# A change to a kernel

A Trainium2 kernel in Tile for eight cores. Each change is traced through the code before it is run; then its result is given, and at the end why.

## The inputs

From the reference program:

~~~python
kernel_name = 'mk_adj_resnorm_d2_adj_r2_885b19'
~~~

The reference program's inputs, by name, type and shape, before any split over the cores:

~~~text
x: bfloat16 [16, 512, 128]
adj: bfloat16 [16, 512, 512]
L0_gnn_w_se: bfloat16 [3, 128]
L0_gnn_b_se: bfloat16 [3]
L0_gnn_conv1_w: bfloat16 [128, 128, 1]
L0_gnn_bn1_g: bfloat16 [128]
L0_gnn_bn1_b: bfloat16 [128]
L0_gnn_bn1_m: bfloat16 [128]
L0_gnn_bn1_v: bfloat16 [128]
L0_gnn_conv2_w: bfloat16 [128, 128, 17]
L0_gnn_bn2_g: bfloat16 [128]
L0_gnn_bn2_b: bfloat16 [128]
L0_gnn_bn2_m: bfloat16 [128]
L0_gnn_bn2_v: bfloat16 [128]
L0_gnn_w_msg: bfloat16 [128, 128]
L0_gnn_b_msg: bfloat16 [128]
L0_gnn_w_ih: bfloat16 [384, 256]
L0_gnn_b_ih: bfloat16 [384]
L0_gnn_w_hh: bfloat16 [384, 128]
L0_gnn_b_hh: bfloat16 [384]
L1_gnn_W1: bfloat16 [5, 128, 256]
L1_gnn_b1: bfloat16 [5, 256]
L1_gnn_W2: bfloat16 [5, 256, 128]
L1_gnn_b2: bfloat16 [5, 128]
L1_gnn_fusion_w: bfloat16 [5]
~~~

## The kernel

This version passes the check below. Parts that the changes do not touch are left out, as marked.

~~~python
import numpy as np
import ml_dtypes
from concourse import bass, mybir
from concourse.libnrt import (
    PhysicalAddress,
    get_dma_mask_from_physical,
    logical_to_physical_core_id,
)
F32 = mybir.dt.float32
F32R = mybir.dt.float32r
BF16 = mybir.dt.bfloat16
ACT = mybir.ActivationFunctionType
ALU = mybir.AluOpType
AX = mybir.AxisListType
EPS = 1e-5
GROUPS = [
# ... lines 17 to 22 left out
ROWS = [(k, g, n) for k, idx in enumerate(GROUPS) for g in range(2) for n in idx]
NR = len(ROWS)
SPANS = []
for _k in range(5):
    _c = [i for i, r in enumerate(ROWS) if r[0] == _k]
# ... lines 28 to 30 left out
    return {"x": (axes, None, None), "adj": (axes, None, None)}
NN = 26
def _bf16_consts():
# ... lines 34 to 67 stand in the diff
    out = outs[0]
    (etab, eo), (ltab, lo) = _bf16_consts()
    edram = nc.inline_tensor(etab, name="etab")
    ldram = nc.inline_tensor(ltab, name="ltab")
    P = "L0_gnn_"
    Q = "L1_gnn_"
    PE = mybir.EngineType.PE
    with (
        tc.sbuf_pool(name="w", bufs=1) as wp,
        tc.sbuf_pool(name="work", bufs=2) as sp,
        tc.psum_pool(name="ps", bufs=8) as pp,
    ):
        def psum(dtype=F32, shape=None):
            return pp.tile(shape or [128, 512], dtype, tag="ps", name="ps")
        def psbf(shape=None):
            return psum(BF16, shape or [128, 1024])
        def row(ap):
# ... lines 85 to 94 stand in the diff
        x_sb = wt("x_sb", [128, 2, 2, 2, 128])
        est = wt("est", [128, etab.shape[1]])
        lst = wt("lst", [128, ltab.shape[1]])
        K = {n: est[:, a:b] for n, (a, b) in eo.items()}
        K |= {n: lst[:, a:b] for n, (a, b) in lo.items()}
        ident = K["ident"]
        c1w_n = wt("c1w_n", [128, 128])
# ... lines 102 to 112 stand in the diff
        bmsg = wt("bmsg", [128, 128])
# ... lines 114 to 121 stand in the diff
        c1T = wt("c1T", [128, 128])
        vecA = wt("vecA", [128, 4], F32)
# ... lines 124 to 130 stand in the diff
        Rt = [wt(f"R{g}", [128, 512], F32R) for g in range(2)]
        c2T = wt("c2T", [128, 17, 128])
# ... lines 133 to 136 left out
        def load_adj(b, g):
            nc.sync.dma_start(
                out=adj_sb[:, b, g], in_=ins["adj"].rearrange("g (b t p) m -> g b p t m", b=2, t=2)[g, b]
            )
        def cols(b, gs=slice(0, 2)):
            return xT[:, gs, b * 256 : b * 256 + 256]
        wps = None
        def dummy(n):
            for _ in range(n):
                nc.tensor.matmul(wps[:], warm[:, 0:128], warm[:], start=True, stop=True)
        def mix(*seqs):
            main, *rest = seqs
            for _ in main:
                for r in rest:
                    next(r, None)
        def drain(*seqs):
            for s in seqs:
                for _ in s:
# ... lines 155 to 161 stand in the diff
            nc.vector.tensor_tensor(dst[:, 1:2], dst[:, 0:1], src[:, 2:3], ALU.mult)
# ... lines 163 to 175 stand in the diff
                for mp in range(2):
                    ps = psum()
                    for i in range(2):
                        mt = 2 * mp + i
                        nc.tensor.matmul(
                            ps[:, i * 256 : i * 256 + 256], Lt[g][:, mt * 128 : mt * 128 + 128],
                            Rt[g][:, b * 256 : b * 256 + 256], start=True, stop=True,
                        )
                    e = sp.tile([128, 512], BF16, name="e", bufs=4)
                    nc.scalar.activation(e[:], ps[:], ACT.Exp)
                    pa = psbf([128, 512])
                    for i in range(2):
                        mt = 2 * mp + i
                        for t in range(2):
                            o = i * 256 + t * 128
                            nc.tensor.transpose(
                                pa[:, o : o + 128], adj_sb[:, b, g, t, mt * 128 : mt * 128 + 128], ident
                            )
                    nc.vector.tensor_tensor(
                        AT[b][g][:, 2 * mp : 2 * mp + 2, :].rearrange("p i n -> p (i n)"), e[:], pa[:], ALU.mult
# ... lines 196 to 216 stand in the diff
            ps = psum()
            for i, g in enumerate(gs):
                for mt in range(4):
                    nc.tensor.matmul(
                        ps[:, i * 256 : i * 256 + 256], msg[g][:, mt, :], AT[b][g][:, mt, :],
                        start=mt == 0, stop=mt == 3,
                    )
                if i < ng - 1:
                    yield
            xn = sp.tile([128, ng, 256], BF16, name=f"xn{ng}")
            nc.scalar.copy(xn[:].rearrange("p g n -> p (g n)"), ps[:, : ng * 256])
            yield xn
        def gru_mm(b, gs):
            g0, ng = gs[0], len(gs)
            sl = slice(g0, g0 + ng)
            if ng == 2:
# ... lines 233 to 250 stand in the diff
                mm("z", 4, xn[:], False, True)
            mm("n", 5, xn[:], False, True)
            if ng == 2:
                mm("z", 4, xn[:], False, True)
            yield pg
        def gates_wide(b, pg):
            t = {n: sp.tile([128, 512], BF16, name=n) for n in ("tr", "tz", "gh", "tn", "q", "d")}
            q2 = sp.tile([128, 512], F32, name="q2")
            nc.scalar.activation(t["gh"][:], pg["h"], ACT.Identity, bias=hb[:, 2:3], scale=0.5)
            nc.scalar.activation(t["tr"][:], pg["r"], ACT.Tanh, bias=hb[:, 0:1], scale=0.5)
            yield
            nc.vector.scalar_tensor_tensor(t["q"][:], t["tr"][:], 1.0, t["gh"][:], ALU.add, ALU.mult)
            nc.vector.tensor_tensor(q2[:], pg["n"], t["q"][:], ALU.add)
            nc.scalar.activation(t["tz"][:], pg["z"], ACT.Tanh, bias=hb[:, 1:2], scale=0.5)
            yield
            nc.scalar.activation(t["tn"][:], q2[:], ACT.Tanh, bias=b_in)
            yield
            nc.vector.tensor_tensor(
                t["d"][:].rearrange("p (g n) -> p g n", g=2), cols(b),
                t["tn"][:].rearrange("p (g n) -> p g n", g=2), ALU.subtract,
            )
            w = sp.tile([128, 2, 256], BF16, name="w")
            nc.vector.scalar_tensor_tensor(
                w[:].rearrange("p g n -> p (g n)"), t["tz"][:], -1.0, t["d"][:], ALU.add, ALU.mult
            )
            gru_out[b, 0] = [(w, "c1")]
            yield
        def gates_half(b, pg, gh, g):
            t = {n: sp.tile([128, 256], BF16, name=f"{n}h") for n in ("tr", "tz", "tn", "q", "c")}
            q2 = sp.tile([128, 256], F32, name="q2h")
# ... lines 281 to 293 stand in the diff
            yield
        gru_out = {}
        def rows(b, gs, dst):
            terms = gru_out[b, gs[0]]
            ng = len(gs)
            py = psum()
            for i, g in enumerate(gs):
                for j in range(2):
                    o = (i * 2 + j) * 128
                    nc.tensor.matmul(py[:, o : o + 128], cols(b)[:, g, j:256:2], K["c4"], start=True, stop=False)
                    for ti, (t, c) in enumerate(terms):
                        nc.tensor.matmul(
                            py[:, o : o + 128], t[:, i, j:256:2], K[c], start=False, stop=ti == len(terms) - 1
                        )
                yield
# ... lines 309 to 319 stand in the diff
            yield
            nc.vector.tensor_tensor(
                dst, py[:, : n * 128].rearrange("p (t d) -> p t d", t=n),
                rstd[:].unsqueeze(2).to_broadcast([128, n, 128]), ALU.mult,
            )
            yield
# ... lines 326 to 461 stand in the diff
        corner = out.rearrange("(r g) n d -> g n r d", g=2)
# ... lines 463 to 473 stand in the diff
        flat = {2: "p d -> p d", 3: "p j d -> p (j d)", 4: "p g j d -> p (g j d)"}
        POOL, SP = mybir.EngineType.Pool, mybir.EngineType.SP
        def store_own(ci):
            for dst, s in own[ci]:
                nc.sync.dma_start(out=dst, in_=s)
        def cores(arm):
            rank = arm.logical % 8
            base = arm.logical - rank
            phys = [logical_to_physical_core_id(base + r, arm.node_id_4, trn_type="TRN2") for r in range(8)]
            incs = [bin(get_dma_mask_from_physical(p, phys[0])).count("1") for p in phys]
            return rank, phys, incs
        def send(cc, ci):
            rcv, ob = pairs[ci]
            for arm in tc.SwitchCoreId([POOL]):
                rank, phys, _ = cores(arm)
                if rank == 0:
                    if ci == 0:
                        cc.wait_entry_barrier(synchronizes=shared)
                    continue
                pa = PhysicalAddress.from_phys(phys[0], node_id=arm.node_id_4)
                o = ob[:]
                d = rcv[:, rank]
                o = o.rearrange(flat[len(o.shape)]) if len(o.shape) > 2 else o
                d = d.rearrange(flat[len(d.shape)]) if len(d.shape) > 2 else d
                cc.remote_dma(
# ... lines 499 to 514 stand in the diff
        with tc.manual_schedule(engines={PE, mybir.EngineType.Activation, mybir.EngineType.DVE, POOL, SP}):
            wps = psum()
            nc.vector.memset(warm[:], 0.0)
            def vec(eng, tile_, i, n, k=1):
                eng.dma_start(out=tile_[i : i + k, :], in_=ins[P + n].rearrange("(a d) -> a d", a=k))
            for g in range(2):
                nc.sync.dma_start(
# ... lines 522 to 552 stand in the diff
            vec(nc.sync, vB, 2, "bn2_m")
            vec(nc.sync, vB, 3, "bn2_v")
            nc.sync.dma_start(out=lst[:], in_=ldram[:, :])
            load_adj(1, 0)
# ... lines 557 to 564 stand in the diff
                for b in range(2):
                    for j in range(2):
                        nc.tensor.matmul(
                            pt[:, b * 256 + j : b * 256 + 256 : 2], x_sb[:, g, b, j, :], ident, start=True, stop=True
                        )
                (nc.vector.tensor_copy if g == 0 else nc.scalar.copy)(xT[:, g], pt[:])
            sm, sm1 = psbf(), psbf()
            nc.tensor.transpose(sm1[:, 0:4], vA[:], ident[0:4, 0:4])
            nc.vector.tensor_copy(vecA[:], sm1[:, 0:4])
# ... lines 574 to 592 stand in the diff
                    nc.tensor.transpose(pt[:, k * 128 : (k + 1) * 128], cw[:, :, k0 + k], ident)
# ... lines 594 to 603 stand in the diff
                yield
                for g in range(2):
                    ps = psum()
                    nc.tensor.matmul(
                        ps[:].rearrange("p (t d) -> p t d", t=4), ones[:, 0:128],
# ... lines 609 to 611 left out
                    for t in range(4):
                        sl = ps[:, t * 128 : (t + 1) * 128]
                        nc.tensor.matmul(
                            sl, xT[:, g, t * 128 : (t + 1) * 128], wmsgT[:], start=False, stop=True,
                            skip_group_check=True,
                        )
# ... lines 618 to 628 stand in the diff
            def gru_weights():
                blocks = [wih_n[:, j, 0:128] for j in range(3)] + [wih_n[:, j, 128:256] for j in range(3)]
                blocks += [whh_n[:, j, :] for j in range(3)]
                for b0 in (0, 6):
                    bl_ = blocks[b0 : b0 + 6]
                    pt = psbf()
                    for j, s in enumerate(bl_):
                        nc.tensor.transpose(pt[:, j * 128 : (j + 1) * 128], s, ident)
                    nc.vector.tensor_copy(
# ... lines 638 to 660 stand in the diff
            run(sim0)
            run(cv0)
# ... lines 663 to 761 stand in the diff
~~~

## The check

Each version is built for the chip and then run in the instruction-level simulator with its race detector on. The run must end, and the outputs must be finite and agree with the reference within bounds. A version can fail by a data race, a semaphore race, a deadlock, NaN or inf, wrong values, a read of memory that it has not written, or a refusal by the build. The simulator fills memory that was never written with NaN and refuses most reads of bytes that still belong to an earlier tile. Tile gives a tile its slot at its first write; tiles of one tag take their slots in the order in which the code first writes them, while other ready work may be reordered; a deadlock over slots is found when the kernel is built. The race detector takes semaphore waits and drains, with what follows from them, as order. Queue order serves between TensorE's matmuls and transposes, except in the row-tile case below; on another engine it does not order a compute instruction's write after an earlier compute instruction's read, whatever the distance. It also counts as data races, when nothing orders them, two engines on one PSUM bank and 32-partition quadrant, reads included; two matmuls from different row tiles of one tiling mode into one bank and quadrant; and two Pool instructions in which different Q7 cores both read or both write the same 16 partitions, the cores being counted from each operand's start partition. A wait on an engine's compute instruction covers its earlier compute instructions. Most reads of SBUF or PSUM bytes last written under another tensor's name are refused, padding included.

## Change 1, to the kernel above

~~~diff
--- before.py
+++ after.py
@@ -34,34 +34,27 @@
     ident = np.eye(128, dtype=np.float32)
     center = ident - 1.0 / 128.0
     spread = np.zeros((128, 128), np.float32)
-    crow = np.zeros((128, 128), np.float32)
+    ccol = np.zeros((128, 2), np.float32)
     for i in range(3):
         spread[i, [i, 3 + i, 64 + i, 70 + i]] = 1.0
         spread[i, [35 + i, 102 + i]] = -1.0
-    crow[0, 0:9] = [0, 0, 0, 0, 0, 0, 1, 1, 1]
-    crow[0, 32:41] = [2, 2, 2, 0, 0, 0, 1, 1, 1]
-    crow[0, 64:73] = [0, 0, 0, 1, 1, 1, 0, 0, 0]
-    crow[0, 96:105] = [1, 1, 1, 1, 1, 1, 0, 0, 0]
-    sel = np.zeros((128, NR), np.float32)
-    for c, (_, g, n) in enumerate(ROWS):
-        sel[g * 32 + n, c] = 1.0
-    selT = np.zeros((128, 64), np.float32)
-    selT[:NR] = sel[:64].T
-    ind = np.zeros((128, NR), np.float32)
-    for c, (k, _, _) in enumerate(ROWS):
+    ccol[0:9, 0] = [0, 0, 0, 0, 0, 0, 1, 1, 1]
+    ccol[32:41, 0] = [2, 2, 2, 0, 0, 0, 1, 1, 1]
+    ccol[64:73, 0] = [0, 0, 0, 1, 1, 1, 0, 0, 0]
+    ccol[96:105, 0] = [1, 1, 1, 1, 1, 1, 0, 0, 0]
+    sel = np.zeros((128, 128), np.float32)
+    ind = np.zeros((128, 128), np.float32)
+    for c, (k, g, n) in enumerate(ROWS):
+        sel[g * 64 + n, c] = 1.0
         ind[k, c] = 1.0
-    indT = np.zeros((128, 8), np.float32)
-    indT[:NR, :5] = ind[:5].T
-    same = np.zeros((128, NR), np.float32)
-    same[:NR] = ind[:5].T @ ind[:5]
     def table(**parts):
         offs, at = {}, 0
         for name, a in parts.items():
             offs[name] = (at, at + a.shape[1])
             at += a.shape[1]
         return np.concatenate(list(parts.values()), axis=1).astype(ml_dtypes.bfloat16), offs
-    early = table(ident=ident, spread=spread, crow=crow)
-    late = table(c1=center, c4=4.0 * center, cn=-center, sel=sel, selT=selT, ind=ind, indT=indT, same=same)
+    early = table(ident=ident, spread=spread, ccol=ccol)
+    late = table(c1=center, c4=4.0 * center, cn=-center, sel=sel, selT=sel.T, ind=ind, indT=ind.T[:, :8], same=ind.T @ ind)
     return early, late
 def kernel(tc, ins, outs):
     nc = tc.nc
@@ -85,10 +78,10 @@
             return ap.rearrange("(a d) -> a d", a=1)
         rcv0 = wp.tile([128, 8, 4, 128], BF16, name="rcv0")
         rcv1 = [wp.tile([128, 8, 2, 128], BF16, name=f"rcv1{g}") for g in range(2)]
-        rcvc = wp.tile([64, 8, 128], BF16, name="rcvc")
+        rcvc = wp.tile([128, 8, 128], BF16, name="rcvc")
         ob0 = wp.tile([128, 2, 2, 128], BF16, name="ob0")
         ob1 = [wp.tile([128, 2, 128], BF16, name=f"ob1{g}") for g in range(2)]
-        oc = wp.tile([64, 128], BF16, name="oc")
+        oc = wp.tile([128, 128], BF16, name="oc")
         def wt(name, shape, dtype=BF16):
             return wp.tile(shape, dtype, name=name)
         warm = wt("warm", [128, 512])
@@ -102,11 +95,12 @@
         mhalf = wt("mhalf", [128, 8], F32)
         tiny = wt("tiny", [1, 2], F32)
         vA = wt("vA", [4, 128])
-        vB = wt("vB", [10, 128])
+        vB = wt("vB", [128, 128])
+        ccol = wt("ccol", [128, 2], F32)
         wse_n = wt("wse_n", [128, 128])
         hpad = wt("hpad", [128, 2, 528])
         ones = wt("ones", [128, 512])
-        ablk = wt("ablk", [64, 64])
+        ablk = wt("ablk", [128, 128])
         cw = wt("cw", [128, 128, 17])
         adj_sb = wt("adj_sb", [128, 2, 2, 2, 512])
         wmsg_n = wt("wmsg_n", [128, 128])
@@ -114,8 +108,8 @@
         wih_n = wt("wih_n", [128, 3, 256])
         whh_n = wt("whh_n", [128, 3, 128])
         fw = wt("fw", [128, 5])
-        b1 = wt("b1", [5, 256])
-        b2 = wt("b2", [5, 128])
+        b1 = wt("b1", [128, 256])
+        b2 = wt("b2", [128, 128])
         w1 = wt("w1", [128, 5, 256])
         w2 = wt("w2", [128, 5, 2, 128])
         xT = wt("xT", [128, 2, 512])
@@ -124,7 +118,7 @@
         vecB = wt("vecB", [128, 10], F32)
         bn1 = wt("bn1", [128, 2], F32)
         bn2 = wt("bn2", [128, 2], F32)
-        hb = wt("hb", [128, 3], F32)
+        hb = wt("hb", [128, 4], F32)
         b_in = vecB[:, 6:7]
         wq = wt("wq", [128, 128])
         Lt = [wt(f"L{g}", [128, 512], F32R) for g in range(2)]
@@ -155,7 +149,7 @@
                     pass
         def rsqrt(dst, src, eps):
             p, n = src.shape
-            nc.vector.tensor_scalar(dst, src, eps, None, ALU.add)
+            nc.gpsimd.tensor_scalar(dst, src, eps, None, ALU.add)
             nc.gpsimd.tensor_tensor(dst, dst, mhalf[0:p, 0:n], ALU.pow)
         def bn_rest(dst, src):
             nc.vector.tensor_tensor(dst[:, 0:1], dst[:, 0:1], src[:, 0:1], ALU.mult)
@@ -163,13 +157,14 @@
             nc.vector.tensor_tensor(dst[:, 1:2], src[:, 1:2], dst[:, 1:2], ALU.subtract)
         def lr_steps(g):
             ps = psum()
-            nc.tensor.matmul(ps[:], K["crow"], ones[:], start=True, stop=False)
-            nc.tensor.matmul(ps[:], wq[:], xT[:, g], start=False, stop=True)
+            nc.tensor.matmul(ps[:], wq[:], xT[:, g], start=True, stop=True)
             yield
             for i, dst in ((0, Lt[g]), (64, Rt[g])):
                 f = sp.tile([9, 512], F32, name="f", bufs=3)
-                nc.scalar.copy(f[:], ps[i : i + 9, :])
-                nc.vector.tensor_tensor(dst[0:9, :], ps[i + 32 : i + 41, :], f[:], ALU.mult)
+                nc.scalar.activation(f[:], ps[i : i + 9, :], ACT.Identity, bias=ccol[i : i + 9, 0:1])
+                nc.vector.scalar_tensor_tensor(
+                    dst[0:9, :], ps[i + 32 : i + 41, :], ccol[i + 32 : i + 41, 0:1], f[:], ALU.add, ALU.mult
+                )
             yield
         def similar(b):
             for g in range(2):
@@ -196,21 +191,20 @@
                     )
                     yield
         xconv = {}
-        def conv(b):
+        def conv(b, gs):
+            ng = len(gs)
+            sl = slice(gs[0], gs[0] + ng)
             ps = psum()
+            pv = ps[:, : ng * 256].rearrange("p (g n) -> p g n", g=ng)
             for k in range(17):
                 s = b * 256 + k
-                nc.tensor.matmul(ps[:], c2T[:, k, :], hpad[:, :, s : s + 256], start=k == 0, stop=k == 16)
+                nc.tensor.matmul(pv, c2T[:, k, :], hpad[:, sl, s : s + 256], start=k == 0, stop=k == 16)
                 if k < 16:
                     yield
-            xconv[b] = sp.tile([128, 2, 256], BF16, name="xconv")
-            cpre = sp.tile([128, 2, 256], BF16, name="cpre")
-            for gs in ([slice(0, 2)] if b == 0 else [slice(0, 1), slice(1, 2)]):
-                nc.vector.scalar_tensor_tensor(
-                    cpre[:, gs], ps[:].rearrange("p (g n) -> p g n", g=2)[:, gs],
-                    bn2[:, 0:1], cols(b, gs), ALU.mult, ALU.add,
-                )
-                nc.vector.tensor_scalar(xconv[b][:, gs], cpre[:, gs], bn2[:, 1:2], 0.0, ALU.add, ALU.max)
+            xc = xconv[b, gs[0]] = sp.tile([128, ng, 256], BF16, name=f"xconv{ng}")
+            cpre = sp.tile([128, ng, 256], BF16, name=f"cpre{ng}")
+            nc.vector.scalar_tensor_tensor(cpre[:], pv, bn2[:, 0:1], cols(b, sl), ALU.mult, ALU.add)
+            nc.vector.tensor_scalar(xc[:], cpre[:], bn2[:, 1:2], 0.0, ALU.add, ALU.max)
             yield
         def nmp(b, gs):
             ng = len(gs)
@@ -233,18 +227,18 @@
                 pg = {n: psum()[:] for n in "hrzn"}
             else:
                 pa, pb = psum(), psum()
-                pg = {"r": pa[:, 0:256], "z": pa[:, 256:512], "n": pb[:, 0:256], "h": gh_ps[:, g0 * 256 : g0 * 256 + 256]}
+                pg = {"h": pa[:, 0:256], "r": pa[:, 256:512], "z": pb[:, 0:256], "n": pb[:, 256:512]}
             def mm(n, i, r, start, stop):
                 nc.tensor.matmul(pg[n], gT[:, i, :], r, start=start, stop=stop, skip_group_check=ng == 1)
             xb = cols(b, sl)
-            mm("h", 8, xb, ng == 2 or g0 == 0, True)
-            mm("r", 6, xb, True, False)
-            mm("z", 7, xb, ng == 2, False)
-            yield
-            xc = xconv[b][:, sl]
+            mm("h", 8, xb, True, True)
+            mm("r", 6, xb, ng == 2, False)
+            mm("z", 7, xb, True, False)
+            yield pg
+            xc = xconv[b, g0][:]
             mm("r", 0, xc, False, False)
             mm("z", 1, xc, False, False)
-            mm("n", 2, xc, True, False)
+            mm("n", 2, xc, ng == 2, False)
             xn = yield
             mm("r", 3, xn[:], False, True)
             if ng == 1:
@@ -281,13 +275,13 @@
             u, v = (sp.tile([128, 1, 256], BF16, name=n) for n in ("u", "v"))
             nc.scalar.activation(t["tr"][:], pg["r"], ACT.Tanh, bias=hb[:, 0:1], scale=0.5)
             nc.vector.scalar_tensor_tensor(t["q"][:], t["tr"][:], 1.0, gh, ALU.add, ALU.mult)
-            yield
-            nc.scalar.activation(t["tz"][:], pg["z"], ACT.Tanh, bias=hb[:, 1:2], scale=0.5)
+            nc.scalar.activation(t["tz"][:], pg["z"], ACT.Tanh, bias=hb[:, 3:4], scale=-0.5)
+            yield
             nc.vector.tensor_tensor(q2[:], pg["n"], t["q"][:], ALU.add)
             yield
-            nc.vector.tensor_scalar(t["c"][:], t["tz"][:], -1.0, 1.0, ALU.mult, ALU.add)
+            nc.scalar.activation(t["tn"][:], q2[:], ACT.Tanh, bias=b_in)
+            nc.vector.tensor_scalar(t["c"][:], t["tz"][:], 1.0, None, ALU.add)
             nc.gpsimd.tensor_tensor(u[:, 0], t["c"][:], cols(b)[:, g], ALU.mult)
-            nc.scalar.activation(t["tn"][:], q2[:], ACT.Tanh, bias=b_in)
             yield
             nc.vector.tensor_tensor(v[:, 0], t["c"][:], t["tn"][:], ALU.mult)
             gru_out[b, g] = [(u, "cn"), (v, "c1")]
@@ -309,11 +303,17 @@
             n = 2 * ng
             ss = sp.tile([128, n], F32, name=f"ss{ng}")
             for t in range(n):
-                junk = sp.tile([128, 128], BF16, name="junk")
-                nc.scalar.activation(
-                    junk[:], py[:, t * 128 : (t + 1) * 128], ACT.Square,
-                    scale=float(np.sqrt((1.0 + EPS) / 128.0)), accum_out=ss[:, t : t + 1],
-                )
+                junk = sp.tile([128, 128], BF16, name="junk", bufs=4)
+                yt = py[:, t * 128 : (t + 1) * 128]
+                if t % 2 and ng == 1:
+                    nc.vector.scalar_tensor_tensor(
+                        junk[:], yt, (1.0 + EPS) / 128.0, yt, ALU.mult, ALU.mult, accum_out=ss[:, t : t + 1]
+                    )
+                else:
+                    nc.scalar.activation(
+                        junk[:], yt, ACT.Square, scale=float(np.sqrt((1.0 + EPS) / 128.0)),
+                        accum_out=ss[:, t : t + 1],
+                    )
             yield
             rstd = sp.tile([128, n], F32, name=f"rstd{ng}")
             rsqrt(rstd[:], ss[:], 4.0 * EPS * EPS)
@@ -326,136 +326,125 @@
         L1 = {}
         def operators():
             for g in range(2):
-                nc.gpsimd.tensor_copy(ablk[g * 32 : g * 32 + 32, g * 32 : g * 32 + 32], adj_sb[0:32, 0, g, 0, 0:32])
-            yield
-            sel = K["sel"][0:64, :]
+                nc.gpsimd.tensor_copy(ablk[g * 64 : g * 64 + 32, g * 64 : g * 64 + 32], adj_sb[0:32, 0, g, 0, 0:32])
+            yield
             va = psum()
-            nc.tensor.matmul(va[0:64, 0:NR], ablk[:], sel, start=True, stop=False)
-            nc.tensor.matmul(va[0:64, 0:NR], ident[0:64, 0:64], sel, start=False, stop=True)
-            nc.tensor.matmul(va[0:NR, 256:261], ones[:, 0:NR], fw[:], start=True, stop=True)
-            v_sb = wt("v_sb", [64, NR])
-            nc.vector.tensor_copy(v_sb[:], va[0:64, 0:NR])
-            fx = wt("fx", [NR, 4], F32)
-            fe = wt("fe", [NR, 5], F32)
-            fo = wt("fo", [NR, 5], F32)
-            fps = va[0:NR, 256:261]
+            nc.tensor.matmul(va[:, 0:128], ablk[:], K["sel"], start=True, stop=False)
+            nc.tensor.matmul(va[:, 0:128], ident, K["sel"], start=False, stop=True)
+            nc.tensor.matmul(va[:, 256:261], ones[:, 0:128], fw[:], start=True, stop=True)
+            v_sb = wt("v_sb", [128, 128])
+            nc.vector.tensor_copy(v_sb[:], va[:, 0:128])
+            fx = wt("fx", [128, 4], F32)
+            fe = wt("fe", [128, 5], F32)
+            fo = wt("fo", [128, 5], F32)
+            fps = va[:, 256:261]
             nc.vector.tensor_reduce(fx[:, 0:1], fps, AX.X, ALU.max)
             nc.vector.tensor_scalar(fx[:, 1:2], fx[:, 0:1], -1.0, None, ALU.mult)
             yield
             am = psum()
-            nc.tensor.matmul(am[0:NR, 0:NR], v_sb[:], sel, start=True, stop=True)
+            nc.tensor.matmul(am[:, 0:128], v_sb[:], K["sel"], start=True, stop=True)
             nc.scalar.activation(fe[:], fps, ACT.Exp, bias=fx[:, 1:2], accum_out=fx[:, 2:3])
-            am_sb = wt("am_sb", [NR, NR], F32)
-            deg = wt("deg", [NR, 4], F32)
+            am_sb = wt("am_sb", [128, 128], F32)
+            deg = wt("deg", [128, 4], F32)
             nc.vector.scalar_tensor_tensor(
-                am_sb[:], am[0:NR, 0:NR], 1.0, K["same"][0:NR, :], ALU.mult, ALU.mult, accum_out=deg[:, 0:1]
+                am_sb[:], am[:, 0:128], 1.0, K["same"], ALU.mult, ALU.mult, accum_out=deg[:, 0:1]
             )
             nc.vector.tensor_scalar(deg[:, 1:2], deg[:, 0:1], 0.0, None, ALU.is_equal)
-            nc.vector.tensor_tensor(deg[:, 2:3], deg[:, 0:1], deg[:, 1:2], ALU.add)
-            nc.gpsimd.tensor_tensor(deg[:, 2:3], deg[:, 2:3], mhalf[0:NR, 0:1], ALU.pow)
-            yield
-            indTf = wt("indTf", [NR, 5], F32)
-            nc.vector.tensor_copy(indTf[:], K["indT"][0:NR, 0:5])
+            nc.gpsimd.tensor_tensor(deg[:, 2:3], deg[:, 0:1], deg[:, 1:2], ALU.add)
+            nc.gpsimd.tensor_tensor(deg[:, 2:3], deg[:, 2:3], mhalf[:, 0:1], ALU.pow)
+            yield
+            indTf = wt("indTf", [128, 5], F32)
+            nc.vector.tensor_copy(indTf[:], K["indT"][:, 0:5])
             nc.vector.scalar_tensor_tensor(fo[:], fe[:], 1.0, indTf[:], ALU.mult, ALU.mult, accum_out=fx[:, 3:4])
-            nw = wt("nw", [NR, 1], F32)
+            nw = wt("nw", [128, 1], F32)
             nc.vector.reciprocal(nw[:], fx[:, 2:3])
             nc.vector.tensor_tensor(nw[:], nw[:], fx[:, 3:4], ALU.mult)
-            sc = wt("sc", [NR, 64])
-            nc.vector.tensor_scalar(sc[:], K["selT"][0:NR, :], nw[:], None, ALU.mult)
+            sc = wt("sc", [128, 128])
+            nc.vector.tensor_scalar(sc[:], K["selT"], nw[:], None, ALU.mult)
             yield
             nc.vector.tensor_tensor(deg[:, 3:4], deg[:, 2:3], deg[:, 1:2], ALU.subtract)
             dinv = deg[:, 3:4]
-            xm = wt("xm", [NR, NR])
+            xm = wt("xm", [128, 128])
             nc.vector.tensor_scalar(xm[:], am_sb[:], dinv, None, ALU.mult)
             yield
             nt = psbf()
-            nc.tensor.transpose(nt[0:NR, 0:NR], xm[:], ident[0:NR, 0:NR])
-            naT = wt("naT", [NR, NR])
-            nc.vector.tensor_scalar(naT[:], nt[0:NR, 0:NR], dinv, None, ALU.mult)
+            nc.tensor.transpose(nt[:, 0:128], xm[:], ident)
+            naT = wt("naT", [128, 128])
+            nc.vector.tensor_scalar(naT[:], nt[:, 0:128], dinv, None, ALU.mult)
             yield
             nas_ps = psum()
-            nc.tensor.matmul(nas_ps[0:64, 0:NR], K["selT"][0:NR, :], naT[:], start=True, stop=True)
-            nas = wt("nas", [64, NR])
-            nc.vector.tensor_copy(nas[:], nas_ps[0:64, 0:NR])
-            nag = wt("nag", [NR, 5, NR])
+            nc.tensor.matmul(nas_ps[:, 0:128], K["selT"], naT[:], start=True, stop=True)
+            nas = wt("nas", [128, 128])
+            nc.vector.tensor_copy(nas[:], nas_ps[:, 0:128])
+            nag = wt("nag", [128, 5, 128])
             for k in range(5):
                 nc.gpsimd.tensor_scalar(nag[:, k, :], naT[:], indTf[:, k : k + 1], None, ALU.mult)
             L1.update(nas=nas, nag=nag, sc=sc)
             yield
         def layer1():
             ((w, _),) = gru_out[0, 0]
-            ind5 = K["ind"][0:5, :]
             py = psum()
-            for g in range(2):
-                sl = py[g * 32 : g * 32 + 32, 0:128]
-                nc.tensor.matmul(sl, xT[:, g, 0:32], K["c4"], start=True, stop=False)
-                nc.tensor.matmul(sl, w[:, g, 0:32], K["c1"], start=False, stop=True)
-            hs = wt("hs", [64, 2], F32)
-            hj = wt("hj", [64, 128])
+            nc.tensor.matmul(py[:, 0:128], xT[:, :, 0:64], K["c4"], start=True, stop=False)
+            nc.tensor.matmul(py[:, 0:128], w[:, :, 0:64], K["c1"], start=False, stop=True)
+            hs = wt("hs", [128, 2], F32)
+            hj = wt("hj", [128, 128])
             nc.scalar.activation(
-                hj[:], py[0:64, 0:128], ACT.Square, scale=float(np.sqrt(1.0 / 128.0)), accum_out=hs[:, 0:1]
+                hj[:], py[:, 0:128], ACT.Square, scale=float(np.sqrt(1.0 / 128.0)), accum_out=hs[:, 0:1]
             )
-            yield
             rsqrt(hs[:, 1:2], hs[:, 0:1], 4.0 * EPS)
             yield
-            h = wt("h", [64, 128])
-            nc.vector.tensor_scalar(h[:], py[0:64, 0:128], hs[:, 1:2], None, ALU.mult)
+            h = wt("h", [128, 128])
+            nc.vector.tensor_scalar(h[:], py[:, 0:128], hs[:, 1:2], None, ALU.mult)
             yield
             ag = psum()
-            nc.tensor.matmul(ag[:, 0:NR], h[:], L1["nas"][:], start=True, stop=True)
-            agT = wt("agT", [128, NR])
-            nc.vector.tensor_copy(agT[:], ag[:, 0:NR])
+            nc.tensor.matmul(ag[:, 0:128], h[:], L1["nas"][:], start=True, stop=True)
+            agT = wt("agT", [128, 128])
+            nc.vector.tensor_copy(agT[:], ag[:, 0:128])
             o1 = psum()
             b1v = b1[:].rearrange("k (p h) -> k h p", h=2)
             w1v = w1[:].rearrange("d k (p h) -> d k h p", h=2)
             for hf in range(2):
                 nc.tensor.matmul(
-                    o1[:, hf * NR : hf * NR + NR], b1v[:, hf, :], ind5,
+                    o1[:, hf * 128 : hf * 128 + 128], b1v[:, hf, :], K["ind"],
                     start=hf == 0, stop=False, skip_group_check=True,
                 )
-            yield
             yield
             for hf in range(2):
                 for k, (a, b) in enumerate(SPANS):
                     nc.tensor.matmul(
-                        o1[:, hf * NR + a : hf * NR + b], w1v[:, k, hf, :], agT[:, a:b],
+                        o1[:, hf * 128 + a : hf * 128 + b], w1v[:, k, hf, :], agT[:, a:b],
                         start=False, stop=True, skip_group_check=True,
                     )
-            o1T = wt("o1T", [128, 2, NR])
-            nc.scalar.activation(o1T[:].rearrange("p h c -> p (h c)"), o1[:, 0 : 2 * NR], ACT.Relu)
-            yield
+            o1T = wt("o1T", [128, 2, 128])
+            nc.scalar.activation(o1T[:].rearrange("p h c -> p (h c)"), o1[:, 0:256], ACT.Relu)
             yield
             s2a = psum()
             s2b = psum()
-            s2 = wt("s2", [NR, 5, 128])
+            s2 = wt("s2", [128, 5, 128])
             for hf in range(2):
-                nc.tensor.matmul(s2a[0:NR, :], o1T[:, hf, :], w2[:, 0:4, hf, :], start=hf == 0, stop=hf == 1)
-            nc.vector.tensor_copy(s2[:, 0:2, :].rearrange("p k e -> p (k e)"), s2a[0:NR, 0:256])
-            nc.scalar.copy(s2[:, 2:4, :].rearrange("p k e -> p (k e)"), s2a[0:NR, 256:512])
+                nc.tensor.matmul(s2a[:], o1T[:, hf, :], w2[:, 0:4, hf, :], start=hf == 0, stop=hf == 1)
             for hf in range(2):
-                nc.tensor.matmul(s2b[0:NR, 0:128], o1T[:, hf, :], w2[:, 4, hf, :], start=hf == 0, stop=hf == 1)
-            nc.vector.tensor_copy(s2[:, 4, :], s2b[0:NR, 0:128])
-            yield
+                nc.tensor.matmul(s2b[:, 0:128], o1T[:, hf, :], w2[:, 4, hf, :], start=hf == 0, stop=hf == 1)
+            nc.scalar.copy(s2[:, 0:4, :].rearrange("p k e -> p (k e)"), s2a[:])
+            nc.vector.tensor_copy(s2[:, 4, :], s2b[:, 0:128])
             yield
             o2 = psum()
-            nc.tensor.matmul(o2[0:NR, 0:128], ind5, b2[:], start=True, stop=False)
-            for k in range(5):
-                nc.tensor.matmul(o2[0:NR, 0:128], L1["nag"][:, k, :], s2[:, k, :], start=False, stop=k == 4)
-            o2s = wt("o2s", [NR, 128])
-            nc.scalar.activation(o2s[:], o2[0:NR, 0:128], ACT.Relu)
-            yield
+            nc.tensor.matmul(o2[:, 0:128], K["ind"], b2[:], start=True, stop=False)
+            for k in (4, 0, 1, 2, 3):
+                nc.tensor.matmul(o2[:, 0:128], L1["nag"][:, k, :], s2[:, k, :], start=False, stop=k == 3)
+            o2s = wt("o2s", [128, 128])
+            nc.scalar.activation(o2s[:], o2[:, 0:128], ACT.Relu)
             yield
             fu = psum()
-            nc.tensor.matmul(fu[0:64, 0:128], ident[0:64, 0:64], h[:], start=True, stop=False)
-            nc.tensor.matmul(fu[0:64, 0:128], L1["sc"][:], o2s[:], start=False, stop=True)
-            st = wt("st", [64, 6], F32)
-            mv = wt("mv", [64, 3], F32)
-            nc.vector.bn_stats(st[:], fu[0:64, 0:128])
+            nc.tensor.matmul(fu[:, 0:128], ident, h[:], start=True, stop=False)
+            nc.tensor.matmul(fu[:, 0:128], L1["sc"][:], o2s[:], start=False, stop=True)
+            st = wt("st", [128, 6], F32)
+            mv = wt("mv", [128, 3], F32)
+            nc.vector.bn_stats(st[:], fu[:, 0:128])
             nc.vector.bn_aggr(mv[:, 0:2], st[:])
             rsqrt(mv[:, 2:3], mv[:, 1:2], EPS)
             yield
-            yield
-            nc.vector.tensor_scalar(oc[:], fu[0:64, 0:128], mv[:, 0:1], mv[:, 2:3], ALU.subtract, ALU.mult)
+            nc.vector.tensor_scalar(oc[:], fu[:, 0:128], mv[:, 0:1], mv[:, 2:3], ALU.subtract, ALU.mult)
             yield
         def ov(b):
             return out.rearrange("g (b p j) d -> b p g (j d)", b=2, j=2)[b]
@@ -463,11 +452,11 @@
         half = ov(1).rearrange("p (r g) e -> g p r e", g=2)
         own = [
             [(ov(0)[13:128, 0:2], ob0[13:128].rearrange("p g j d -> p g (j d)"))],
-            [(out[g, 0:NN], oc[g * 32 : g * 32 + NN]) for g in range(2)],
+            [(out[g, 0:NN], oc[g * 64 : g * 64 + NN]) for g in range(2)],
         ] + [[(ov(1)[:, g], ob1[g][:].rearrange("p j d -> p (j d)"))] for g in range(2)]
         theirs = [
             [(ov(0)[13:128, 2:16], rcv0[13:128, 1:8].rearrange("p r (g j) d -> p (r g) (j d)", g=2))],
-            [(corner[g, 0:NN, 1:8], rcvc[g * 32 : g * 32 + NN, 1:8]) for g in range(2)],
+            [(corner[g, 0:NN, 1:8], rcvc[g * 64 : g * 64 + NN, 1:8]) for g in range(2)],
         ] + [[(half[g][:, 1:8], rcv1[g][:, 1:8].rearrange("p r j d -> p r (j d)"))] for g in range(2)]
         pairs = [(rcv0, ob0), (rcvc, oc), (rcv1[0], ob1[0]), (rcv1[1], ob1[1])]
         shared = [r[:] for r, _ in pairs]
@@ -499,16 +488,19 @@
                     d, o, remote_sem=cc.sems[ci], local_sem=cc.sems[4 + ci], pid=pa.pnc, routing_id=pa.rid,
                     dma_engine_mask=get_dma_mask_from_physical(phys[rank], phys[0]),
                 )
-        def receive(cc, cis):
+        def receive(cc, ci):
+            rcv = pairs[ci][0]
             for arm in tc.SwitchCoreId([POOL, SP]):
                 rank, phys, incs = cores(arm)
-                for ci in cis:
-                    rcv, ob = pairs[ci]
-                    if rank == 0:
-                        cc.wait_inc(cc.sems[ci], sum(incs[1:]), acquire=[rcv[:]])
-                        for dst, s in theirs[ci]:
-                            nc.sync.dma_start(out=dst, in_=s)
-                    else:
+                if rank == 0:
+                    cc.wait_inc(cc.sems[ci], sum(incs[1:]), acquire=[rcv[:]])
+                    for dst, s in theirs[ci]:
+                        nc.sync.dma_start(out=dst, in_=s)
+        def sent(cc):
+            for arm in tc.SwitchCoreId([POOL]):
+                rank, phys, incs = cores(arm)
+                if rank != 0:
+                    for ci, (_, ob) in enumerate(pairs):
                         cc.wait_inc(
                             cc.sems[4 + ci], incs[rank], acquire_for_writing=[ob[:]], block_collective=True
                         )
@@ -522,31 +514,32 @@
                     out=x_sb[:, g].rearrange("p b j d -> p b (j d)"),
                     in_=ins["x"].rearrange("g (b p j) d -> g p b (j d)", b=2, j=2)[g],
                 )
+            nc.gpsimd.memset(wse_n[:], 0.0)
             nc.scalar.dma_start(out=est[:], in_=edram[:, :])
             nc.sync.dma_start(out=c1w_n[:], in_=ins[P + "conv1_w"].rearrange("o i k -> o (i k)"))
             vec(nc.scalar, vA, 1, "bn1_b")
+            nc.scalar.dma_start(out=wse_n[0:3, :], in_=ins[P + "w_se"][:, :])
             vec(nc.gpsimd, vA, 3, "bn1_v")
             vec(nc.gpsimd, vA, 2, "bn1_m")
             vec(nc.gpsimd, vA, 0, "bn1_g")
-            nc.gpsimd.memset(wse_n[:], 0.0)
-            nc.gpsimd.dma_start(out=wse_n[0:3, :], in_=ins[P + "w_se"][:, :])
             for a in (0, 64):
                 nc.sync.dma_start(out=cw[:, a : a + 64, :], in_=ins[P + "conv2_w"][:, a : a + 64, :])
             nc.gpsimd.memset(mhalf[:], -0.5)
-            nc.scalar.activation(tiny[:, 1:2], mhalf[0:1, 0:1], ACT.Exp)
+            nc.gpsimd.memset(tiny[:], 0.0)
+            nc.scalar.activation(tiny[:, 1:2], tiny[:, 0:1], ACT.Exp)
             nc.vector.memset(ones[:], 1.0)
             nc.vector.memset(hpad[:, :, 0:8], 0.0)
             nc.vector.memset(hpad[:, :, 520:528], 0.0)
             for t in (Lt[0], Rt[0], Lt[1], Rt[1]):
                 nc.vector.memset(t[:].bitcast(F32), 0.0)
             nc.gpsimd.memset(bmsg[:], 0.0)
+            nc.gpsimd.memset(vB[:], 0.0)
             nc.gpsimd.memset(fw[:], 0.0)
-            nc.gpsimd.memset(ablk[:], 0.0)
             nc.gpsimd.dma_start(out=bmsg[0:1, :], in_=row(ins[P + "b_msg"]))
+            vec(nc.gpsimd, vB, 0, "bn2_g")
             load_adj(0, 0)
             nc.sync.dma_start(out=wmsg_n[:], in_=ins[P + "w_msg"][:, :])
             load_adj(0, 1)
-            vec(nc.gpsimd, vB, 0, "bn2_g")
             nc.sync.dma_start(out=wih_n[:], in_=ins[P + "w_ih"].rearrange("(j o) i -> o j i", j=3))
             nc.sync.dma_start(out=whh_n[:], in_=ins[P + "w_hh"].rearrange("(j o) i -> o j i", j=3))
             vec(nc.sync, vB, 1, "bn2_b")
@@ -557,8 +550,6 @@
             load_adj(1, 1)
             nc.sync.dma_start(out=w1[:], in_=ins[Q + "W1"].rearrange("g d e -> d g e"))
             nc.sync.dma_start(out=w2[:], in_=ins[Q + "W2"].rearrange("g (p h) e -> p g h e", h=2))
-            nc.sync.dma_start(out=b1[:], in_=ins[Q + "b1"][:, :])
-            nc.sync.dma_start(out=b2[:], in_=ins[Q + "b2"][:, :])
             dummy(5)
             for g in range(2):
                 pt = psum()
@@ -574,19 +565,24 @@
             rsqrt(bn1[:, 0:1], vecA[:, 3:4], EPS)
             nc.tensor.transpose(sm[:, 0:128], c1w_n[:], ident)
             nc.vector.tensor_copy(c1T[:], sm[:, 0:128])
+            wqp = psum()
+            nc.tensor.matmul(wqp[:, 0:128], wse_n[:], K["spread"], start=True, stop=True)
             dummy(1)
             cps = [psum() for _ in range(2)]
             for g in range(2):
                 nc.tensor.matmul(cps[g][:], c1T[:], xT[:, g], start=True, stop=True)
-            wqp = psum()
-            nc.tensor.matmul(wqp[:, 0:128], wse_n[:], K["spread"], start=True, stop=True)
             nc.vector.tensor_copy(wq[:], wqp[:, 0:128])
+            nc.vector.tensor_copy(ccol[:], K["ccol"])
+            bn_rest(bn1, vecA)
+            def hidden(a, b):
+                for g in range(2):
+                    nc.scalar.activation(
+                        hpad[:, g, 8 + a : 8 + b], cps[g][:, a:b], ACT.Relu, bias=bn1[:, 1:2], scale=bn1[:, 0:1]
+                    )
+            hidden(0, 264)
             lr = [lr_steps(g) for g in range(2)]
             next(lr[0])
-            bn_rest(bn1, vecA)
-            for g in range(2):
-                nc.scalar.activation(hpad[:, g, 8:520], cps[g][:], ACT.Relu, bias=bn1[:, 1:2], scale=bn1[:, 0:1])
-            dummy(1)
+            next(lr[1])
             for k0, kn in ((0, 6), (6, 6), (12, 5)):
                 pt = psbf()
                 for k in range(kn):
@@ -594,10 +590,13 @@
                 nc.vector.tensor_copy(
                     c2T[:, k0 : k0 + kn, :].rearrange("p k o -> p (k o)"), pt[:, : kn * 128]
                 )
-            next(lr[1])
             vec(nc.gpsimd, vB, 4, "b_ih", 3)
             vec(nc.gpsimd, vB, 7, "b_hh", 3)
             nc.gpsimd.dma_start(out=fw[0:1, :], in_=row(ins[Q + "fusion_w"]))
+            for t in (ablk, b1, b2):
+                nc.gpsimd.memset(t[:], 0.0)
+            nc.sync.dma_start(out=b1[0:5, :], in_=ins[Q + "b1"][:, :])
+            nc.sync.dma_start(out=b2[0:5, :], in_=ins[Q + "b2"][:, :])
             def msgs():
                 nc.tensor.transpose(sm[:, 256:384], wmsg_n[:], ident)
                 nc.vector.tensor_copy(wmsgT[:], sm[:, 256:384])
@@ -618,11 +617,12 @@
                     nc.scalar.activation(msg[g][:].rearrange("p t d -> p (t d)"), ps[:], ACT.Relu)
                     yield
             def biases():
-                nc.tensor.transpose(sm[:, 384:394], vB[:], ident[0:10, 0:10])
+                nc.tensor.transpose(sm[:, 384:512], vB[:], ident)
                 nc.vector.tensor_copy(vecB[:], sm[:, 384:394])
                 rsqrt(bn2[:, 0:1], vecB[:, 3:4], EPS)
-                nc.vector.tensor_scalar(hb[:], vecB[:, 7:10], 0.5, None, ALU.mult)
+                nc.vector.tensor_scalar(hb[:, 0:3], vecB[:, 7:10], 0.5, None, ALU.mult)
                 nc.vector.scalar_tensor_tensor(hb[:, 0:2], vecB[:, 4:6], 0.5, hb[:, 0:2], ALU.mult, ALU.add)
+                nc.vector.tensor_scalar(hb[:, 3:4], hb[:, 1:2], -1.0, None, ALU.mult)
                 yield
                 bn_rest(bn2, vecB)
                 yield
@@ -638,23 +638,22 @@
                         gT[:, b0 : b0 + len(bl_), :].rearrange("p k o -> p (k o)"), pt[:, : len(bl_) * 128]
                     )
                     yield
-            cv0 = conv(0)
+            cv0 = conv(0, [0, 1])
             ops, sim0, gw, bi, ms = operators(), similar(0), gru_weights(), biases(), msgs()
             gm = gru_mm(0, [0, 1])
             def run(gen, n=1):
                 for _ in range(n):
                     r = next(gen)
                 return r
-            run(ms)
+            run(cv0, 3)
             run(lr[0])
-            run(cv0, 2)
-            run(ms)
-            run(cv0)
             run(ms)
             run(cv0, 2)
+            run(ms, 2)
             run(lr[1])
             run(cv0, 2)
             run(sim0)
+            run(ops)
             run(cv0)
             run(gw)
             run(cv0)
@@ -663,99 +662,98 @@
             run(gw)
             run(cv0)
             run(sim0)
+            run(ops)
             run(cv0)
             run(bi)
             run(cv0)
             run(sim0)
+            run(ops)
             run(cv0)
             run(bi)
-            run(cv0, 3)
+            hidden(264, 512)
+            run(cv0)
+            run(ops)
+            run(cv0)
             run(gm)
+            run(cv0)
             run(ops)
             nm = nmp(0, [0, 1])
             run(nm)
             run(ops)
             xn = run(nm)
+            run(ops)
             with tc.collective(replica_groups=[list(range(8))], shared_outs=shared, sems=8) as cc:
                 run(gm)
                 pg = gm.send(xn)
-                gt, sim1, cv1 = gates_wide(0, pg), similar(1), conv(1)
+                gt, sim1, cv1 = gates_wide(0, pg), similar(1), [conv(1, [g]) for g in range(2)]
+                gmh = [gru_mm(1, [g]) for g in range(2)]
                 run(gt, 2)
+                run(sim1, 2)
+                run(gt, 2)
+                run(cv1[0], 9)
                 run(sim1)
-                run(ops)
-                run(cv1, 2)
-                run(gt, 2)
-                run(cv1, 1)
+                run(cv1[0], 8)
                 run(sim1)
-                run(ops, 2)
-                run(cv1, 1)
-                run(sim1)
-                run(cv1, 1)
-                run(ops)
-                run(sim1)
-                run(cv1, 1)
+                def head(g):
+                    p = run(gmh[g])
+                    ghh = sp.tile([128, 256], BF16, name="ghh")
+                    nc.scalar.activation(ghh[:], p["h"], ACT.Identity, bias=hb[:, 2:3], scale=0.5)
+                    return ghh
+                gh0 = head(0)
                 rw, l1 = rows(0, [0, 1], ob0[:].rearrange("p g j d -> p (g j) d")), layer1()
                 run(l1)
+                xn0 = run(nmp(1, [0]))
                 run(rw, 2)
+                run(gmh[0])
+                run(rw)
+                pg0 = gmh[0].send(xn0)
                 run(l1)
-                run(rw, 2)
-                run(ops)
-                run(cv1, 2)
+                g0 = gates_half(1, pg0, gh0[:], 0)
+                run(cv1[1], 2)
+                run(g0)
                 run(l1)
-                run(cv1, 2)
+                run(rw)
+                run(g0)
+                run(cv1[1], 3)
                 run(l1)
-                run(cv1, 1)
+                run(g0)
                 run(rw)
                 store_own(0)
                 send(cc, 0)
-                run(l1)
-                run(cv1, 2)
-                run(l1)
-                run(cv1, 2)
-                run(l1)
-                while next(cv1, 1) != 1:
-                    pass
-                gh_ps = psum()
-                gm0, gm1 = gru_mm(1, [0]), gru_mm(1, [1])
-                run(gm0)
-                run(gm1)
-                ghh = sp.tile([128, 2, 256], BF16, name="ghh")
-                nc.scalar.activation(
-                    ghh[:].rearrange("p g n -> p (g n)"), gh_ps[:], ACT.Identity, bias=hb[:, 2:3], scale=0.5
-                )
-                xn0 = run(nmp(1, [0]))
-                next(l1, None)
-                xn1 = run(nmp(1, [1]))
-                run(gm0)
-                pg0 = gm0.send(xn0)
-                g0 = gates_half(1, pg0, ghh[:, 0], 0)
-                run(g0)
-                next(l1, None)
-                run(gm1)
-                pg1 = gm1.send(xn1)
-                g1 = gates_half(1, pg1, ghh[:, 1], 1)
-                run(g0)
-                run(g1)
-                run(g0)
-                run(g1)
+                receive(cc, 0)
+                run(cv1[1], 4)
                 run(g0)
                 rw0 = rows(1, [0], ob1[0][:])
+                run(l1)
+                run(cv1[1], 4)
                 run(rw0)
+                run(cv1[1], 2)
+                run(rw0)
+                run(l1)
+                run(cv1[1], 2)
+                gh1 = head(1)
+                xn1 = run(nmp(1, [1]))
+                run(rw0)
+                run(gmh[1])
+                pg1 = gmh[1].send(xn1)
+                run(l1)
+                run(rw0)
+                store_own(2)
+                send(cc, 2)
+                receive(cc, 2)
+                g1 = gates_half(1, pg1, gh1[:], 1)
                 run(g1)
-                run(rw0)
+                run(g1, 2)
+                drain(l1)
                 run(g1)
                 rw1 = rows(1, [1], ob1[1][:])
+                run(rw1, 2)
                 run(rw1)
-                run(rw0)
-                run(rw1)
-                drain(l1)
                 store_own(1)
                 send(cc, 1)
-                drain(rw0)
-                store_own(2)
-                receive(cc, [0, 1])
-                send(cc, 2)
+                receive(cc, 1)
                 drain(rw1)
                 store_own(3)
                 send(cc, 3)
-                receive(cc, [2, 3])
+                receive(cc, 3)
+                sent(cc)
~~~

### Trace

1. The hunks in order.
 - Tables: `crow` becomes `ccol` [128,2]; `sel`, `selT`, `ind`, `same` go to 128 columns, with group stride 64.
 - Tiles: `rcvc`, `oc`, `ablk`, `vB`, `b1`, `b2` grow to 128 partitions; `ccol` (F32) is new; `hb` gets a fourth column.
 - `rsqrt`: the add moves from VectorE to Pool.
 - `lr_steps`: the constant-row matmul goes, and `ccol` enters as ACT bias and as DVE scalar.
 - `conv` takes `gs`, with `xconv[b, g0]`.
 - `gru_mm` half: banks pa = h,r and pb = z,n; the first yield gives pg.
 - `gates_half`: the sign is folded into `hb[:, 3:4]`.
 - `rows`: for `ng == 1`, odd squares move to VectorE.
 - `operators` and `layer1`: 128 wide, fewer yields.
 - Stores: offset g*64; `receive` is per index; a new `sent` comes last.
 - Setup: memsets, DMA queues, `hidden` in two parts, a new schedule.

2. Tables and new operands: who writes before the first read? `nc.gpsimd.memset(vB[:], 0.0)` precedes the row loads, and `sm[:, 384:512]` then takes a full transpose. `ablk`, `b1`, `b2` are memset in one loop before the 5-row loads and before `ops` first runs. `ccol` is filled by `nc.vector.tensor_copy(ccol[:], K["ccol"])` before the second step of `lr`. `oc` gets all 128 rows from one `tensor_scalar`, so the [128,128] remote send reads written bytes. Closed.

3. `rsqrt` on Pool: is any `src` in PSUM? The sources are `vecA`, `vecB`, `ss`, `hs`, `mv`, all SBUF. The pow that follows uses the same partitions from start 0, so the same cores. Legal.

4. `hidden(0, 264)` writes hpad columns 8..271. `conv(0)` at k=16 reads 16..271, and at k=0 reads 0..255 with 0..7 memset. The rest, up to 519, arrives before `conv(1, ...)`. Covered exactly. `cps` stays live longer: live banks then are sm, two cps, cv0 and va, plus ps and pa of `similar`, seven of eight; `wps` ends at `dummy(1)`. It fits.

5. Generator counts. `conv` yields 16 + 1 = 17. cv0 is run 3+2+2+1+1, once on line 662, then seven more times: 17, before the second `run(gm)`. `cv1[0]`: 9+8 = 17. `cv1[1]`: 2+3+4+4+2+2 = 17. `ops` yields 7 and is run 7 times, so `L1` is filled before `layer1`. g0 and g1: 4 each. rw: 5. rw0: 4. No StopIteration and no missing `xconv` key.

6. Half banks: pa holds h (`start=True`, complete at once), then r with start False. The start cleared the bank's bits, so r's first matmul overwrites and later ones add. pb: z starts, and n with False overwrites its own columns first. No second start falls in an open group. Sound.

7. `gates_half`: tz is now tanh(-(0.5 z + b)), and c = tz + 1 equals the old 1 - tanh. `hb[:, 3:4]` is written after `hb[:, 0:2]` is complete. Same value.

8. Communication: rank 0 waits in `receive(cc, 0)` on Pool while the other ranks' sends depend on their own work and on the entry barrier, and the wait on local sems in `sent` follows all sends. Could the early Pool wait starve a peer? Rank 0 passes `wait_entry_barrier` in `send(cc, 0)` first. No cycle shows.

9. `lr_steps`. Loop i=0: `f[:]` is an SBUF tile starting at partition 0. The ACT bias `ccol[0:9]` starts with its input. Then `nc.vector.scalar_tensor_tensor(dst[0:9, :], ps[i + 32 : i + 41, :], ccol[i + 32 : i + 41, 0:1], f[:], ALU.add, ALU.mult)`: in0 is PSUM at partition 32, the pointer scalar is SBUF at partition 32, in1 `f` is SBUF at partition 0. For i=64 the scalar starts at 96 and `f` again at 0. Is this pair of SBUF starts allowed? The Trainium skill's VectorE page says the compiler back end compares the start partitions of the SBUF inputs, pointer scalar included, of `scalar_tensor_tensor` and refuses the instruction with NCC_IBIR297 when they differ. Its exemption is for a pointer scalar in PSUM; `ccol` is an SBUF tile. Starts 32 against 0 and 96 against 0 differ, on all four executions (two g, two i). The removed form had one SBUF input only, `f`, so it did not meet this test.

10. `rows` with `ng == 1`, t=1: `nc.vector.scalar_tensor_tensor(junk[:], yt, (1.0 + EPS) / 128.0, yt, ...)`, where `yt = py[:, 128:256]`, a PSUM tile from `psum()`. Both tensor inputs are PSUM. The Trainium skill's PSUM page allows a VectorE instruction at most one tensor input from PSUM and says the second is read as zeros without an error. Were it to run so on the chip, `ss[:, 1:2]` would be 0 and rstd about 1/sqrt(4 EPS²), giving finite wrong rows. It breaks an operand rule too, in both `rw0` and `rw1`.

11. `layer1` first matmul: `xT[:, :, 0:64]` is a 2 x 64 stationary of 128 columns, so row g*64+n. `sel[g * 64 + n, c]` and the stores at `g * 64` agree. `b1v` on hf=1 uses start False on cleared bits in columns 128..255 and overwrites. All 256 columns of o1 are written before the Relu. Fine.

12. Weighing. Schedules, counts, banks and stores close. Two VectorE operand faults remain, both in instructions emitted on every schedule. The mismatched SBUF starts in `lr_steps` are met when the kernel is built, before any value is computed; the two-PSUM square in `rows` would otherwise show as wrong values, or be refused as well. The forecast is a refusal by the build, with wrong values next in likelihood.

Verdict before the run: the build refuses it (chance of passing: 17 in 100).

### Result

The version was refused by the build.

~~~text
AssertionError: matmul: the stationary operand (lhsT) lowers to [[1024, 128], [512, 2], [1, 64]], which must be a [K, M] pattern with exactly one free dimension (got 3 dims including the partition dim); slice or rearrange lhsT so its free dims merge (the compiler back end: "RHS AP can only have one free dimension")
~~~

## Trying a fix

The message asks for a stationary operand with one free dimension and got [[1024, 128], [512, 2], [1, 64]]. That is `xT[:, :, 0:64]` in `layer1`: a row of `xT` holds 2 x 512 = 1024 elements, and 64 elements of each group are taken 512 apart, so the two free dims cannot merge. The change set this off by joining the old per-group matmuls into one 128-column stationary. The next line repeats the slip: `w[:, :, 0:64]` has groups 256 apart. Each matmul must take one group and still put row g * 64 + n where `sel` and the stores expect it. Output slices `py[g * 64 : g * 64 + 64, 0:128]` do this without a packing copy, and each group's start clears only its own two quadrants.

~~~diff
--- before.py
+++ after.py
@@ -385,6 +385,8 @@
             ((w, _),) = gru_out[0, 0]
             py = psum()
-            nc.tensor.matmul(py[:, 0:128], xT[:, :, 0:64], K["c4"], start=True, stop=False)
-            nc.tensor.matmul(py[:, 0:128], w[:, :, 0:64], K["c1"], start=False, stop=True)
+            for g in range(2):
+                sl = py[g * 64 : g * 64 + 64, 0:128]
+                nc.tensor.matmul(sl, xT[:, g, 0:64], K["c4"], start=True, stop=False)
+                nc.tensor.matmul(sl, w[:, g, 0:64], K["c1"], start=False, stop=True)
             hs = wt("hs", [128, 2], F32)
             hj = wt("hj", [128, 128])
~~~

Each stationary now has one free dim of 64 unit-step elements, and the two groups write all 128 rows of `py` before the square reads them. No tile or yield is added, so bank and generator counts stay. The main risk is a fault the refusal hid: the square in `rows` with two PSUM inputs comes later in the code, and the differing SBUF starts in `lr_steps` may be checked later still. That leaves the outcome near even. Chance of passing: 46 in 100.

The patched version was refused by the build.

~~~text
AssertionError: scalar_tensor_tensor: in0 and in1 cannot both be in PSUM; an instruction reads at most one non-scalar input from PSUM (copy one to SBUF first)
~~~

### A second try, on top of the first

The stationary fault is gone; a second one that it hid now shows, the one step 10 found. For `ng == 1` and odd t, the square in `rows` passes `yt`, a slice of the PSUM tile `py`, as in0 and as in1. The message allows one non-scalar PSUM input. `yt` must be copied to SBUF and squared from there, which keeps the square on VectorE; both `rw0` and `rw1` take this line. Step 9's operand fault is mended too, although this message does not name it: in `lr_steps` the pointer scalar starts at 32 or 96 and `f` at 0, both in SBUF. The Trainium skill's VectorE page says the compiler back end refuses that. Writing `f` at partition i + 32 makes both starts equal, while the activation's input and bias stay at i.

~~~diff
--- before.py
+++ after.py
@@ -161,8 +161,9 @@
             yield
             for i, dst in ((0, Lt[g]), (64, Rt[g])):
-                f = sp.tile([9, 512], F32, name="f", bufs=3)
-                nc.scalar.activation(f[:], ps[i : i + 9, :], ACT.Identity, bias=ccol[i : i + 9, 0:1])
+                f = sp.tile([128, 512], F32, name="f", bufs=3)
+                fv = f[i + 32 : i + 41, :]
+                nc.scalar.activation(fv, ps[i : i + 9, :], ACT.Identity, bias=ccol[i : i + 9, 0:1])
                 nc.vector.scalar_tensor_tensor(
-                    dst[0:9, :], ps[i + 32 : i + 41, :], ccol[i + 32 : i + 41, 0:1], f[:], ALU.add, ALU.mult
+                    dst[0:9, :], ps[i + 32 : i + 41, :], ccol[i + 32 : i + 41, 0:1], fv, ALU.add, ALU.mult
                 )
             yield
@@ -307,6 +308,8 @@
                 yt = py[:, t * 128 : (t + 1) * 128]
                 if t % 2 and ng == 1:
+                    yc = sp.tile([128, 128], F32, name="yc")
+                    nc.vector.tensor_copy(yc[:], yt)
                     nc.vector.scalar_tensor_tensor(
-                        junk[:], yt, (1.0 + EPS) / 128.0, yt, ALU.mult, ALU.mult, accum_out=ss[:, t : t + 1]
+                        junk[:], yc[:], (1.0 + EPS) / 128.0, yc[:], ALU.mult, ALU.mult, accum_out=ss[:, t : t + 1]
                     )
                 else:
~~~

The square now has two SBUF inputs at partition 0 and no PSUM input, and the pointer scalar in `lr_steps` starts with `fv`. The tag `yc` adds two slots of 512 bytes per partition; `f` keeps its 2048 bytes per slot, and only the nine written rows are read. No PSUM tile or yield is added. Open risks are a slot deadlock in the new schedule or a race between Pool instructions such as the `ablk` memset and copies. Chance of passing: 62 in 100.

The patched version passed the check.

The passing run bears out both shown causes: one group per stationary operand, and no second PSUM input in the square. The patched version was not run on a chip. The first try says that the square in `rows` "comes later in the code"; `rows` stands above `layer1` in the file, and its one-group square is only emitted later, when `rw0` runs. The patch cures both, giving up the merged stationary for two matmuls per group and adding a VectorE copy before each odd square. "Step 9's operand fault" is not proven: neither refusal names those lines.

## Why change 1 failed

For the first refusal the deciding rule is in the message: the stationary operand needs exactly one free dimension. The old kernel looped over g and gave `xT[:, g, 0:32]` and `w[:, g, 0:32]`, one free dimension each, which protected these lines.

The second rule comes from the next refusal: a VectorE instruction reads at most one tensor input from PSUM. The old squares in `rows` were all ScalarE activations with `py` as their single tensor input, so the rule did not touch them.

On a chip. The build refuses this version, so no program exists and nothing reaches a chip.

The trace in hindsight. Refusal was forecast, but by a wrong cause. Step 11 passed the guilty line: "`xT[:, :, 0:64]` is a 2 x 64 stationary of 128 columns"; it has two free dims that do not merge, and is refused. Step 12 rests on "The mismatched SBUF starts in `lr_steps` are met when the kernel is built"; what the build met first was the matmul in `layer1`, then the square in `rows`. Both refusals came from code emitted after the `lr_steps` instructions and named neither them nor NCC_IBIR297, so no run bears out step 9's refusal. Step 10 holds: the build refuses the two-PSUM square, which step 12 left open with "or be refused as well". Step 8's "rank 0 waits in `receive(cc, 0)` on Pool" is false: without `block_collective` that call holds no engine; the later reads of `rcv0` wait. Step 1's "fewer yields" holds for `layer1` only: `operators` yields seven times before and after the change.

To carry over. When a change merges per-group matmuls into one by slicing a middle axis whole, write out the stationary operand's [step, count] list: unless the outer step equals inner count times inner step, two free dims of more than one element do not merge and, without `perf_mode=DoubleRow`, the build refuses the operand. When it moves a ScalarE square of a PSUM tile to VectorE, count the PSUM tensor inputs: a square written as a product has two.
